# A change to a kernel

A Trainium2 kernel in raw Bass. Each change is traced through the code before it is run; then its result is given, and at the end why.

## The inputs

The reference program's inputs, by name, type and shape:

~~~text
x: float32 [4, 512, 256]
ctx_768: float32 [4, 1601, 192]
L0_attn_w_r: float32 [256, 256]
L0_attn_w_k: float32 [256, 256]
L0_attn_w_v: float32 [256, 256]
L0_attn_w_g: float32 [256, 256]
L0_attn_w_o: float32 [256, 256]
L0_attn_time_maa_k: float32 [256]
L0_attn_time_maa_v: float32 [256]
L0_attn_time_maa_r: float32 [256]
L0_attn_time_maa_g: float32 [256]
L0_attn_time_decay: float32 [16]
L0_attn_time_faaaa: float32 [16]
L0_attn_ln_g: float32 [256]
L0_attn_ln_b: float32 [256]
L0_xattn_W_d2v: float32 [256, 192]
L0_xattn_b_d2v: float32 [256]
L0_xattn_W_img: float32 [256, 256]
L0_xattn_b_img: float32 [256]
L0_xattn_W_txt: float32 [256, 256]
L0_xattn_b_txt: float32 [256]
L0_xattn_W_att0: float32 [128, 256]
L0_xattn_b_att0: float32 [128]
L0_xattn_W_att1: float32 [128, 256]
L0_xattn_b_att1: float32 [128]
L0_xattn_W_f1: float32 [1024, 512]
L0_xattn_b_f1: float32 [1024]
L0_xattn_W_f2: float32 [256, 1024]
L0_xattn_b_f2: float32 [256]
L0_ffn_Wg: float32 [256, 8]
L0_ffn_gamma: float32 [8, 256]
L0_ffn_beta: float32 [8, 256]
L0_ffn_W1: float32 [8, 256, 1024]
L0_ffn_b1: float32 [8, 1024]
L0_ffn_W2: float32 [8, 1024, 256]
L0_ffn_b2: float32 [8, 256]
L1_attn_W_qkv: float32 [768, 256]
L1_attn_b_qkv: float32 [768]
L1_attn_W_proj: float32 [256, 256]
L1_attn_b_proj: float32 [256]
L1_attn_gamma: float32 [256]
L1_attn_beta: float32 [256]
L1_xattn_Wq: float32 [256, 256]
L1_xattn_bq: float32 [256]
L1_xattn_Wk: float32 [192, 256]
L1_xattn_bk: float32 [256]
L1_xattn_Wv: float32 [192, 256]
L1_xattn_bv: float32 [256]
L1_xattn_Wo: float32 [256, 256]
L1_xattn_bo: float32 [256]
L1_ffn_wqkv: float32 [2, 256, 1536]
L1_ffn_q_scale: float32 [2, 64]
L1_ffn_k_scale: float32 [2, 64]
L1_ffn_wo: float32 [2, 512, 256]
L1_ffn_ln_g: float32 [2, 256]
L1_ffn_ln_b: float32 [2, 256]
L1_ffn_w1: float32 [2, 256, 1364]
L1_ffn_b1: float32 [2, 1364]
L1_ffn_w2: float32 [2, 682, 256]
L1_ffn_b2: float32 [2, 256]
~~~

## The kernel

This version passes the check below. Parts that the changes do not touch are left out, as marked.

~~~python
from collections import namedtuple
from contextlib import ExitStack
import numpy as np
import concourse.bass as bass
from concourse import mybir
F32 = mybir.dt.float32
BF16 = mybir.dt.bfloat16
ALU = mybir.AluOpType
ACT = mybir.ActivationFunctionType
AX = mybir.AxisListType
P = 128
B, T, D = 4, 512, 256
NTOK = B * T
TILES = NTOK // P
TPB = T // P
HALVES = D // P
# ... lines 17 to 22 left out
NE, FF = 8, 1024
H0, N0 = 16, 16
HX, NX = 8, 32
HL, NL = 8, 64
INNER = HL * NL
HID = int(D * 4 * 2 / 3)
HT = -(-HID // P)
# ... lines 30 to 41 left out
def offsets(items):
    at, n = {}, 0
    for name, width in items:
        at[name] = (n, width)
# ... lines 46 to 91 left out
    def up(self, by=1):
        self.line[1] += by
        return self.line[0], by
    def __call__(self, n):
        return self.line[0], self.base + n
    def now(self):
        return self.line[0], self.line[1]
class Use:
    def __init__(self, m, bank, signalled=True):
        self.empty = m.emptied[bank], m.uses[bank]
        m.uses[bank] += 1
        m.fills[bank] += signalled
        self.full = m.filled[bank], m.fills[bank]
        self.done = m.emptied[bank], m.uses[bank]
        self.fill = m.filled[bank], 1
        self.free = m.emptied[bank], 1
        self.ap = m.psum[:, bank, :]
        self.wide = m.psum[:, bank:bank + 2, :].rearrange("p b c -> p (b c)") if bank < 7 else None
class Machine:
# ... lines 111 to 116 left out
    def signals(self, names, first=0):
        names = names.split()
        while len(self.lines) < first + len(names):
            sem = self.ctx.enter_context(self.nc.semaphore("signal%d" % len(self.lines)))
            self.lines.append([sem, 0])
        return namedtuple("Signals", names)(*[Signal(line) for line in self.lines[first:first + len(names)]])
    def banks(self, steps, banks, signalled=True):
        return {step: Use(self, banks[n % len(banks)], signalled) for n, step in enumerate(steps)}
    def const(self, name, rows=P):
        o, w = CONST_AT[name]
        return self.consts[0:rows, o:o + w]
    def col(self, name, n=0, rows=P):
        o, _ = COL_AT[name]
        return self.cols[0:rows, o + n:o + n + 1]
# ... lines 131 to 134 left out
    steps, done = [], 0
    for n, step in enumerate(main):
        want = len(side) * (n + 1) // len(main)
        steps += [step] + side[done:want]
        done = want
# ... lines 140 to 142 left out
def ordinals(plan):
    seen, at = {}, {}
    for step in plan:
        seen[step[0]] = at[step] = seen.get(step[0], 0) + 1
    return at
def norm_dve(m, s, nth, src, dst, tiles, eps_col=0):
# ... lines 149 to 153 left out
    for i in tiles:
        v.bn_aggr(m.mv[:, i, :], m.stats[:, i, :]).then_inc(*s.variance.up())
    v.wait_ge(*s.deviation(nth))
    v.reciprocal(m.rstd[:, a:b], m.std[:, a:b]).then_inc(*s.v_step.up())
    v.wait_ge(*s.v_step.now())
    for i in tiles:
        v.tensor_scalar(dst[:, i, :], src[:, i, :], m.mv[:, i, 0:1], m.rstd[:, i:i + 1],
                        ALU.subtract, ALU.mult).then_inc(*s.normed.up())
def norm_act(m, s, nth, tiles, eps_col=0):
    act = m.nc.scalar
    a, b = tiles[0], tiles[-1] + 1
    act.wait_ge(*s.variance(len(tiles) * nth))
    act.activation(m.std[:, a:b], m.mv[:, a:b, 1], ACT.Sqrt, bias=m.eps[:, eps_col:eps_col + 1]).then_inc(*s.deviation.up())
def group(g):
    return range(TPB * g, TPB * (g + 1))
def turn_pe(m, use, src, g, h):
    pe = m.nc.tensor
    pe.wait_ge(*use.empty)
    for n in range(TPB):
        ins = pe.transpose(use.ap[:, n * P:(n + 1) * P], src[:, TPB * g + n, h * P:(h + 1) * P], m.const("ident"))
    ins.then_inc(*use.fill)
def rwkv_plan():
    def produce(b):
        return ([[("x_step", b)], [("mix", b, "r")], [("mix", b, "k")]] + [[("receptance", b, c)] for c in range(2)]
# ... lines 178 to 199 stand in the diff
    for b in range(B):
        side = finish(b - 1) if b else []
        more = produce(b + 1) if b + 1 < B else []
        plan += flat(mingle(attend(b), mingle(side, more) if b else more))
    return plan + flat(finish(B - 1))
def rwkv(m):
    nc = m.nc
    with ExitStack() as ctx:
        sb = lambda name, shape, dt=F32: ctx.enter_context(nc.sbuf_tensor(name, list(shape), dt))
        ring = lambda name, n, shape: [sb("%s%d" % (name, i), shape) for i in range(n)]
        t = {"w_" + n: sb("w_" + n, [P, HALVES, D]) for n in "rkvgo"}
        t.update(rate_row=sb("rate_row", [P, H0]), rate_col=sb("rate_col", [P, 2]),
# ... lines 212 to 231 stand in the diff
            if step[0] in kinds:
                steps.append(step)
            elif step[0] == "open" and step[2] < TPB - 1:
                steps.append(("outer",) + step[1:])
# ... lines 236 to 243 stand in the diff
        rwkv_act(m, s, t, plan, at, use)
        rwkv_pool(m, s, t, plan, at, use)
        last = [use["channels", B - 1, 0].done, use["channels", B - 1, 1].done, s.headed.now()]
        settle(m, last)
def settle(m, last):
    nc = m.nc
# ... lines 250 to 265 left out
def rwkv_pe(m, s, t, plan, at, use):
# ... lines 267 to 270 left out
    for step in plan:
        kind = step[0]
        if kind in ("receptance", "key", "gate"):
# ... lines 274 to 276 left out
            if c == 0:
                pe.wait_ge(*s.mixed(at["mix", b, name]))
# ... lines 279 to 283 left out
        elif kind in ("key_tok", "value"):
# ... lines 285 to 287 left out
            if name == "v" and pair == 0:
                pe.wait_ge(*s.mixed(at["mix", b, name]))
# ... lines 290 to 297 left out
        elif kind == "open":
# ... lines 299 to 312 left out
            if c < TPB - 1:
                u = use["outer", b, c]
                if c == 0:
                    pe.wait_ge(*use["key_tok", b, 1].done)
                    pe.wait_ge(*use["value", b, 1].done)
                pe.wait_ge(*u.empty)
                for h in range(HALVES):
                    ins = pe.matmul(u.ap[:, h * P:(h + 1) * P], t["k_tok"][b % 2][:, c, h * P:(h + 1) * P],
# ... lines 321 to 342 stand in the diff
                ins = pe.matmul(y_bank[lane:lane + 32, (q // 2) * P:(q // 2 + 1) * P], pad, masked[:, a, :],
                                start=False, stop=False, skip_group_check=True)
            ins.then_inc(*s.multiplied.up())
        elif kind == "center":
            b, h = step[1:]
            u = use[step]
            if h == 0:
                pe.wait_ge(*use["open", b, TPB - 1].done)
# ... lines 351 to 361 stand in the diff
            if pair == 0:
                pe.wait_ge(*s.gated(2 * b + 2))
                pe.wait_ge(*s.o_loaded(16))
            pe.wait_ge(*u.empty)
            for n in range(2):
                tl = 2 * pair + n
                for h in range(HALVES):
                    ins = pe.matmul(u.ap[:, n * D:(n + 1) * D], t["y_ch"][b % 2][:, h, tl * P:(tl + 1) * P],
                                    t["w_o"][:, h, :], start=h == 0, stop=h == 1)
            ins.then_inc(*u.fill)
        elif kind == "channels":
            b, = step[1:]
            pe.wait_ge(*s.normed(TPB * b + TPB))
            for h in range(HALVES):
                turn_pe(m, use["channels", b, h], m.x_tok, b, h)
def rwkv_dve(m, s, t, plan, at, use):
    v = m.nc.vector
    for n, value in enumerate((1e-5, 1e-6, 64e-5, 0.0)):
        v.memset(m.eps[:, n:n + 1], value).then_inc(*s.eps.up())
# ... lines 381 to 383 left out
    for step in plan:
        kind = step[0]
        if kind == "x_step":
            b, = step[1:]
            xs, x = t["x_step"][b % 2], m.x_ch[:, :, b * T:(b + 1) * T]
# ... lines 389 to 400 left out
                ins = v.scalar_tensor_tensor(t["mix"][n % 3][:, c, :], t["x_step"][b % 2][:, c, :], m.col("maa_" + name, c),
                                             m.x_ch[:, c, b * T:(b + 1) * T], ALU.mult, ALU.add)
            ins.then_inc(*s.mixed.up())
        elif kind == "tables":
# ... lines 405 to 408 left out
            for h in range(H0):
                v.scalar_tensor_tensor(t["wmat"][:, h, :], m.const("ident"), m.row("faaaa", h, h + 1),
                                       t["wmat"][:, h, :], ALU.mult, ALU.add).then_inc(*s.tables.up())
            v.wait_ge(*s.tables.now())
        elif kind == "receptance":
            b, c = step[1:]
            v.wait_ge(*use[step].done)
            if b > 1 and c == 0:
                v.wait_ge(*s.multiplied(4 * TPB * (b - 1)))
            v.tensor_tensor(t["r_state"][b % 2][:, c, :].rearrange("p (n t) -> p n t", t=P),
                            t["r_ch"][b % 2][:, c, :].rearrange("p (n t) -> p n t", t=P),
                            t["wquery"][:, c, :].unsqueeze(1).to_broadcast([P, TPB, P]), ALU.mult).then_inc(*s.r_state.up())
        elif kind == "key_tok":
            b, pair = step[1:]
            if b > 1 and pair == 0:
                v.wait_ge(*s.multiplied(4 * TPB * (b - 1)))
            v.wait_ge(*use[step].full)
            v.tensor_tensor(t["k_tok"][b % 2][:, 2 * pair:2 * pair + 2, :].rearrange("p s (h n) -> p s h n", n=N0),
                            use[step].ap.rearrange("p (s h n) -> p s h n", s=2, n=N0),
                            t["wkey"][:].unsqueeze(1).unsqueeze(3).to_broadcast([P, 2, H0, N0]),
                            ALU.mult).then_inc(*use[step].free)
        elif kind == "open":
            b, c = step[1:]
            if c < TPB - 1:
                u = use["outer", b, c]
                outer = t["outer"][c % 2]
                old, new = t["state"][(TPB * b + c) % 2], t["state"][(TPB * b + c + 1) % 2]
                v.wait_ge(*u.full)
                v.tensor_tensor(outer[:], u.ap[:, 0:D].rearrange("p (h v) -> p h v", v=P),
                                m.const("diag16").unsqueeze(1).to_broadcast([P, 2, P]), ALU.mult).then_inc(*u.free)
                v.wait_ge(*u.done)
                if c == 0:
                    v.wait_ge(*s.zeroed(b + 1))
                v.wait_ge(*s.state_read(TPB * b + c + 1))
                for h in range(HALVES):
                    ins = v.scalar_tensor_tensor(new[:, h, :], old[:, h, :], t["wstate"][:, h:h + 1], outer[:, h, :],
                                                 ALU.mult, ALU.add)
# ... lines 446 to 474 stand in the diff
            b, pair = step[1:]
            tile = b * TPB + 2 * pair
            x = m.x_tok[:, tile:tile + 2, :]
            v.wait_ge(*s.tok_loaded(16))
            v.wait_ge(*use[step].full)
            v.tensor_tensor(x, use[step].ap.rearrange("p (x d) -> p x d", x=2), x, ALU.add).then_inc(*use[step].free)
        elif kind == "norm":
            b, = step[1:]
            v.wait_ge(*use["project", b, 1].done)
# ... lines 484 to 489 left out
def rwkv_act(m, s, t, plan, at, use):
    act = m.nc.scalar
    act.wait_ge(*s.params(48))
    act.wait_ge(*s.eps(4))
    for step in plan:
        kind = step[0]
        if kind == "tables":
# ... lines 497 to 500 left out
            for h in range(H0):
                act.activation(t["wmat"][:, h, :], m.const("expo"), ACT.Exp, scale=t["nrate_row"][:, h:h + 1])
            for c in range(2):
                act.activation(t["wquery"][:, c, :], m.const("ramp"), ACT.Exp, scale=t["nrate_col"][:, c:c + 1])
            act.activation(t["wstate"][:], t["nrate_col"][:], ACT.Exp, scale=float(P))
            act.activation(t["wkey"][:], t["nrate_row"][:], ACT.Exp, scale=m.const("left")).then_inc(*s.decays.up())
        elif kind in ("receptance", "key", "gate"):
            b, c = step[1:]
            name, u = {"receptance": "r_ch", "key": "k_ch", "gate": "gate"}[kind], use[step]
            if b > 1 and c == 0:
                if kind == "receptance":
# ... lines 512 to 518 stand in the diff
            if kind == "gate":
                act.activation(t["gate"][b % 2][:, c, :], u.ap, ACT.Silu).then_inc(*u.free)
            else:
                act.copy(t[name][b % 2][:, c, :], u.ap).then_inc(*u.free)
        elif kind == "value":
            b, pair = step[1:]
# ... lines 525 to 527 left out
            if b > 1 and pair == 0:
                act.wait_ge(*s.multiplied(4 * TPB * (b - 1)))
            act.wait_ge(*u.full)
            for n in range(2):
                ins = act.copy(t["v_tok"][b % 2][:, 2 * pair + n, :, 0:3:2, :],
                               u.ap[:, n * D:(n + 1) * D].rearrange("p (q x c) -> p q x c", x=2, c=N0))
            ins.then_inc(*u.free)
        elif kind == "product":
            b, c, q = step[1:]
            u = use["open", b, c]
            if q == 3:
                if b > 1 and c == 0:
                    act.wait_ge(*use["project", b - 2, 1].full)
                act.wait_ge(*s.multiplied(at[step]))
                act.copy(t["y_ch"][b % 2][:, :, c * P:(c + 1) * P],
                         u.ap[:, 0:D].rearrange("p (h t) -> p h t", t=P)).then_inc(*u.free)
# ... lines 544 to 558 stand in the diff
        elif kind == "channels":
            b, = step[1:]
            u = use["channels", b, 0]
            act.wait_ge(*u.full)
            act.wait_ge(*s.mixed(4 * b + 4))
            act.copy(m.x_ch[:, 0, b * T:(b + 1) * T], u.ap).then_inc(*u.free)
def rwkv_pool(m, s, t, plan, at, use):
    g = m.nc.gpsimd
    for n in range(2):
        g.memset(t["v_tok"][n][:, :, :, 1, :], 0.0).then_inc(*s.v_zero.up())
    for step in plan:
# ... lines 570 to 575 stand in the diff
        elif kind == "heads":
            b, c, h = step[1:]
            n = at[step] - 1
            if c == 0 and h == 0:
# ... lines 580 to 588 stand in the diff
                if b:
                    g.wait_ge(*s.state_read(TPB * b - 1))
                    g.wait_ge(*s.updated((TPB - 1) * b))
                g.memset(t["state"][(TPB * b) % 2][:], 0.0).then_inc(*s.zeroed.up())
KEYS = B * S2
CHUNKS = [(b * S2 + -(-n * S2 // 4), b * S2 + -(-(n + 1) * S2 // 4)) for b in range(B) for n in range(4)]
# ... lines 595 to 599 left out
def attention_plan(layer):
    plan = [("score", layer, 0, 0), ("score", layer, 0, 1), ("exp", layer, 0)]
    for n in range(ITEMS):
        more = n + 1 < ITEMS
        plan += [("turn", layer, n, 0), ("turn", layer, n, 1), ("copy", layer, n, 0), ("copy", layer, n, 1)]
        plan += [("score", layer, n + 1, 0)] if more else []
        plan += [("later", layer, n - 1)] if n else []
        plan += [("turn", layer, n, 2), ("turn", layer, n, 3), ("copy", layer, n, 2), ("copy", layer, n, 3)]
        plan += [("score", layer, n + 1, 1), ("exp", layer, n + 1)] if more else []
        plan += [("product", layer, n)]
# ... lines 610 to 615 left out
        sb = lambda name, shape, dt=F32, ctx=outer: ctx.enter_context(nc.sbuf_tensor(name, list(shape), dt))
# ... lines 617 to 624 left out
        steps = [("peak", 3), ("spread", 3), ("sum", 0)] + [("text", g, o) for g in range(4) for o in range(HALVES)]
# ... lines 626 to 644 left out
        use = m.banks(steps, (4, 5, 6, 7))
        for part in range(2):
# ... lines 647 to 693 left out
def peak_pe(m, s, t, use, nth, slot):
    pe = m.nc.tensor
    u = use["peak", slot]
    pe.wait_ge(*s.peak(nth))
    pe.wait_ge(*u.empty)
    pe.transpose(u.ap[0:1, 0:P], t["mcols"][:, 39:40], m.const("ident")).then_inc(*u.fill)
# ... lines 700 to 703 left out
def peak_dve(m, s, t, use, slot, first, end):
# ... lines 705 to 715 left out
    v.reciprocal(t["inv"][:, sl], t["iscale"][:, sl]).then_inc(*s.scaled.up())
# ... lines 717 to 731 left out
        ins = v.tensor_scalar(t["wscale"][:, j], u.ap[:, j], 1.0 / (p * c * w), 1e-5, ALU.mult, ALU.max)
# ... lines 733 to 781 left out
    for n, (name, rows) in enumerate((("d2v", CP), ("img", P))):
# ... lines 783 to 814 left out
    for n, (name, rows) in enumerate((("d2v", CP), ("img", P), ("att0", P))):
# ... lines 816 to 833 left out
def bitnet_inputs_act(m, s, t, use):
# ... lines 835 to 839 left out
    for g in range(4):
        for o in range(HALVES):
            u = use["text", g, o]
            act.wait_ge(*u.full)
            act.activation(t["fused"][:, o, g * BANK:(g + 1) * BANK], u.ap, ACT.Identity, scale=t["s_out"][:, 4:5],
                           bias=m.col("b_txt", o)).then_inc(*u.free)
    for n, (name, rows) in enumerate((("d2v", CP), ("img", P), ("att", P))):
# ... lines 847 to 850 left out
        if n < 2:
            for c, (c0, c1) in enumerate(CHUNKS):
                for o in range(HALVES):
                    u = use[name, c, o]
                    act.wait_ge(*u.full)
                    act.activation(t["wide"][:, o, c0:c1], u.ap[:, 0:c1 - c0], ACT.Identity, scale=t["s_out"][:, n:n + 1],
                                   bias=m.col("b_" + name, o),
# ... lines 858 to 863 left out
def bitnet_attention_pe(m, s, t, use, layer, plan):
# ... lines 865 to 887 left out
    for step in plan:
        kind = step[0]
        if kind == "score":
            n, part = step[2:]
# ... lines 892 to 899 left out
        elif kind == "turn":
            n, g = step[2:]
            u = use[step]
            pe.wait_ge(*use["score", layer, n, g // 2].done)
# ... lines 904 to 920 left out
        elif kind == "later":
            n, = step[2:]
            u = use[step]
            pe.wait_ge(*use["product", layer, n].done)
            pe.wait_ge(*u.empty)
            pe.transpose(u.ap[:, 0:P], t["o_tok"][n % 2][:], m.const("ident")).then_inc(*u.fill)
# ... lines 927 to 931 left out
def bitnet_attention_dve(m, s, t, use, layer, plan):
# ... lines 933 to 950 left out
    for step in plan:
        kind = step[0]
        if kind == "score":
            n, part = step[2:]
            a, e = PARTS[part]
            v.wait_ge(*use[step].full)
            v.tensor_reduce(t["maxes"][:, n, part:part + 1], use[step].wide[:, 0:e - a], AX.X, ALU.max).then_inc(*s.v_step.up())
# ... lines 958 to 964 left out
        elif kind == "copy":
            n, g = step[2:]
            if g % 2:
                u = use["turn", layer, n, g]
                rows, cnt = (P, 4) if 4 * g + 4 <= KT else (KLAST, 1)
                if n > 1:
                    v.wait_ge(*use["product", layer, n - 2].full)
# ... lines 972 to 974 left out
        elif kind == "product":
# ... lines 976 to 978 left out
            v.wait_ge(*use["score", layer, n, 1].done)
            v.tensor_tensor(r, t["sums"][:, n, 0:1], t["sums"][:, n, 1:2], ALU.add).then_inc(*s.v_step.up())
            v.wait_ge(*s.v_step.now())
            v.reciprocal(r, r).then_inc(*s.v_step.up())
# ... lines 983 to 998 left out
def bitnet_attention_act(m, s, t, use, layer, plan):
    act = m.nc.scalar
    for c, (c0, c1) in enumerate(CHUNKS):
        u = use["keys", layer, c]
        act.wait_ge(*u.full)
        act.activation(t["keys"][:, c0:c1], u.ap[:, 0:c1 - c0], ACT.Identity, scale=t["s_out"][:, 2 + layer:3 + layer],
                       bias=m.col("b_att%d" % layer)).then_inc(*u.free)
    for step in plan:
        kind = step[0]
        if kind == "exp":
# ... lines 1009 to 1012 left out
            for part, (a, e) in enumerate(PARTS):
                u = use["score", layer, n, part]
                act.activation(t["probs"][n % 2][:, a:e], u.wide[:, 0:e - a], ACT.Exp, bias=t["nmax"][:, n, 0:1], scale=1.0 / 16.0,
                               accum_out=t["sums"][:, n, part:part + 1]).then_inc(*u.free)
        elif kind == "copy":
            n, g = step[2:]
            if g % 2 == 0:
                u = use["turn", layer, n, g]
                if n > 1:
                    act.wait_ge(*use["product", layer, n - 2].full)
                act.wait_ge(*u.full)
                act.copy(t["turned"][n % 2][:, 4 * g:4 * g + 4, :].rearrange("p a q -> p (a q)"), u.ap).then_inc(*u.free)
def bitnet_ffn_pool(m, s):
    g = m.nc.gpsimd
    g.tensor_tensor(m.x_tok[:], m.x_tok[:], m.row("b_f2").unsqueeze(1).to_broadcast([P, TILES, D]), ALU.add).then_inc(*s.biased.up())
def bitnet_ffn_pe(m, s, t, use):
    pe = m.nc.tensor
    done = 8 + 96
# ... lines 1031 to 1048 left out
    for tile in range(TILES):
# ... lines 1050 to 1056 left out
        if tile % 4 == 3 and tile > 4:
            g = tile // 4 - 1
            pe.wait_ge(*s.normed(TPB * g + TPB))
            for h in range(HALVES):
                turn_pe(m, use["channels", g, h], m.x_tok, g, h)
    pe.wait_ge(*s.normed(TILES))
# ... lines 1063 to 1115 left out
def bitnet_ffn_act(m, s, t, use):
# ... lines 1117 to 1122 left out
    for b in range(B):
        for ft in range(8):
            u = use["hidden", b, ft]
            act.wait_ge(*u.full)
            act.activation(t["hid"][:, ft, b * T:(b + 1) * T], u.ap, ACT.Relu, scale=t["s_out"][:, 5:6],
                           bias=t["hbias"][:, ft, b:b + 1]).then_inc(*u.free)
# ... lines 1129 to 1141 left out
PAIRS = 2
SLOT = 2 * P
SLOTS = PAIRS * NTOK // SLOT + NE - 1
# ... lines 1145 to 1149 left out
    plan = [("turn", 0)]
# ... lines 1151 to 1167 left out
        sb = lambda name, shape, dt=F32: ctx.enter_context(nc.sbuf_tensor(name, list(shape), dt))
# ... lines 1169 to 1177 left out
        raw, rows = sb("moe_raw", [P, 2 * 1024]), sb("moe_rows", [P, TILES, D])
        quarter = lambda a, n, dt=F32: a.rearrange("p (n c) -> p n c", c=BANK)[:, n, :].rearrange("p (a c) -> p a c", c=SLOT)
        flat_rows = rows[:].rearrange("p t d -> p (t d)")
        t.update(raw=[raw[:, 0:1024], raw[:, 1024:2048], m.x_ch[:, 1, 0:1024], m.x_ch[:, 1, 1024:2048]],
                 hat=rows, value=[quarter(raw[:], n) for n in range(2)], act=[quarter(raw[:], 2 + n) for n in range(2)],
                 x_in=[quarter(flat_rows, n) for n in range(3)], y_out=[quarter(flat_rows, 3 + n) for n in range(2)],
                 gates=flat_rows[0:NE, 5 * BANK:6 * BANK],
                 x=[flat_rows[:, (6 + n) * BANK:(7 + n) * BANK].bitcast(BF16).rearrange("p (x h c) -> p x h c", x=2, h=HALVES)
                    for n in range(2)],
# ... lines 1187 to 1193 left out
        plan = slots_plan()
        steps = [("gate",), ("place",)] + [p for p in plan]
        steps += [("channels", g, h) for g in range(B) for h in range(HALVES)]
        use = m.banks(steps, tuple(range(8)))
# ... lines 1198 to 1203 left out
def piece(t, p):
    e, part = divmod(p, 4)
# ... lines 1206 to 1221 left out
def experts_sp(m, s, moved, t, use, plan):
# ... lines 1223 to 1225 left out
    for p in range(PIECES):
        e, part = divmod(p, 4)
# ... lines 1228 to 1246 left out
    for step in plan:
        kind, j = step[:2]
# ... lines 1249 to 1265 left out
    before, every = t["seen"][0][:, EARLY - 1:EARLY + TILES - 1, :], t["seen"][0][:, EARLY + TILES - 1, :]
# ... lines 1267 to 1276 left out
    for step in plan:
        kind, j = step[:2]
# ... lines 1279 to 1330 left out
def experts_dve(m, s, moved, t, use, plan):
# ... lines 1332 to 1339 left out
    shape, n = [P, TILES, NE, NE], TILES * NE * NE
# ... lines 1341 to 1357 left out
    now = [a[:, EARLY:, :] for a in seen]
# ... lines 1359 to 1384 left out
    spread = m.x_ch[:, 0, 1024:1024 + PAIRS * TILES * NE].rearrange("p (k t e) -> p k t e", k=PAIRS, e=NE)
# ... lines 1386 to 1403 left out
    for name, width in (("gamma", HALVES), ("beta", HALVES), ("b1", 8)):
        o, _ = COL_AT["moe_" + name]
        every = m.cols[:, o:o + NE * width].rearrange("p (e f) -> p f e", f=width)
        shape = [P, SLOTS, width, NE]
# ... lines 1408 to 1434 left out
    for step in plan:
        kind, j = step[:2]
# ... lines 1437 to 1469 left out
def experts_act(m, s, t, use, plan):
# ... lines 1471 to 1485 left out
    for step in plan:
        kind, j = step[:2]
        u = use[step]
        if kind == "turn":
# ... lines 1490 to 1492 left out
            for h in range(HALVES):
                ins = act.activation(t["value"][j % 2][:, h, :], u.ap[:, h * SLOT:(h + 1) * SLOT], ACT.Identity,
                                     scale=t["gamma"][:, j, h:h + 1], bias=t["beta"][:, j, h:h + 1])
# ... lines 1496 to 1546 left out
CV = P + 8
def linear_plan():
    plan = [("inputs", 0)]
# ... lines 1550 to 1564 left out
def linear_attention(m, kept):
    nc = m.nc
    with ExitStack() as ctx:
        sb = lambda name, shape, dt=F32: ctx.enter_context(nc.sbuf_tensor(name, list(shape), dt))
        ring = lambda name, n, shape: [sb("%s%d" % (name, i), shape) for i in range(n)]
        t = dict(wqkv=sb("la_wqkv", [P, HALVES, 3 * D]), wproj=sb("la_wproj", [P, HALVES, D]), q=ring("la_q", 2, [P, HALVES, T]),
                 low=ring("la_min", 2, [P, BANK]), kv=ring("la_kv", 2, [P, 2 * D]), k_phi=ring("la_k", 2, [P, TPB, D]),
                 v_tok=ring("la_v", 2, [P, TPB, HALVES, P + 1]), kvd=ring("la_kvd", 2, [P, HALVES, CV]), den=ring("la_den", 2, [P, H0]),
                 o_tok=ring("la_o", 2, [P, TPB, D]), o_ch=ring("la_oc", 2, [P, HALVES, T]),
                 rg=ring("la_rg", 2, [P, HALVES, T]), **kept)
        t.update(w_f=sb("xa_w_f", [P, 4, D]), ctx_f=sb("xa_ctx_f", [P, 2, S2]), c_high=sb("xa_c_high", [P, S2 + 1], BF16),
                 c_low=sb("xa_c_low", [P, S2 + 1], BF16), c_both=sb("xa_c_both", [P, S2 + 1], BF16),
                 k_hl=[sb("xa_k_hl%d" % n, [P, 2, S2], BF16)[:] for n in range(2)])
# ... lines 1578 to 1580 left out
        plan = linear_plan()
        norms = [p for p in plan if p[0] in ("project", "close")]
        nth = {p: n + 1 for n, p in enumerate(norms)}
        steps = []
        for step in plan:
# ... lines 1586 to 1594 left out
        use = m.banks(steps, (4, 5, 6, 7))
        use.update(m.banks([p for p in plan if p[0] in ("keys", "value")], (0, 2)))
# ... lines 1597 to 1603 left out
def linear_sp(m, s, t, use, plan):
# ... lines 1605 to 1613 left out
    for step in plan:
        kind, b = step[0], step[-1]
        if kind == "regroup":
            oc = t["o_ch"][b % 2]
# ... lines 1618 to 1650 left out
    for step in plan:
        kind, b = step[0], step[-1]
        if kind in PREPARED:
# ... lines 1654 to 1715 left out
    for step in plan:
        kind, b = step[0], step[-1]
        if kind in PREPARED:
# ... lines 1719 to 1746 left out
                v.tensor_tensor(kvd[:, h, 0:P], u.ap[:, o:o + P], m.const("diag16"), ALU.mult)
                ins = v.tensor_scalar(kvd[:, h, P:CV], m.const("head16"), u.ap[:, o + P:o + P + 1], None, ALU.mult)
# ... lines 1749 to 1793 left out
def linear_act(m, s, t, use, plan, nth):
    act = m.nc.scalar
    act.wait_ge(*s.ones(2))
    for step in plan:
        kind, b = step[0], step[-1]
        if kind in PREPARED:
# ... lines 1800 to 1816 left out
        elif kind == "regroup":
            oc = t["o_ch"][b % 2]
# ... lines 1819 to 1824 left out
        elif kind in ("project", "close"):
# ... lines 1826 to 1833 left out
    for step in plan:
        kind, b = step[0], step[-1]
# ... lines 1836 to 1850 left out
    pe, kind = m.nc.tensor, step[0]
# ... lines 1852 to 1877 left out
    v, kind = m.nc.vector, step[0]
    if kind == "weights":
        for n, (src, high, low, rows) in enumerate(weight_parts(t)):
# ... lines 1881 to 1894 left out
        u, k, rows = use[step], min(2, KT - kt0), keys_of(kt0)
# ... lines 1896 to 1901 left out
    act, kind = m.nc.scalar, step[0]
    if kind == "weights":
        act.wait_ge(*s.xw_loaded(16 * 6))
        for src, high, low, rows in weight_parts(t):
# ... lines 1906 to 1952 left out
    plan = asked(0) + [("parts", B - 1), ("context", B - 1)] + asked(1) + mingle(rest, maxima[:lead])
# ... lines 1954 to 1962 left out
    done = 0
# ... lines 1964 to 1973 left out
        done = max(done, upto)
    return plan
def cross_attention(m, kept):
    nc = m.nc
    with ExitStack() as ctx:
        sb = lambda name, shape, dt=F32: ctx.enter_context(nc.sbuf_tensor(name, list(shape), dt))
# ... lines 1980 to 1987 left out
        at = 0
        def take(n, shape, dt=F32):
# ... lines 1990 to 1998 left out
        t.update(exps=take(EXPS, (HU, T)), o_tok=take(2, (TPB, D)), o_ch=take(1, (HALVES, T))[0])
        with ExitStack() as pctx:
            at = 0
# ... lines 2002 to 2009 left out
        plan = cross_plan()
        wide, use = [], {}
# ... lines 2012 to 2050 left out
    for step in plan:
        kind = step[0]
# ... lines 2053 to 2077 left out
def cross_pe(m, s, t, use, plan):
    pe = m.nc.tensor
    for step in plan:
        kind = step[0]
# ... lines 2082 to 2092 left out
        elif kind in PREPARED:
            prepare_pe(m, s, t, use, step, AHEAD)
        elif kind == "maximum":
            n, a, qt, part = step[1:]
# ... lines 2097 to 2179 left out
def cross_dve(m, s, t, use, plan):
# ... lines 2181 to 2184 left out
    for step in plan:
        kind = step[0]
        if kind in PREPARED:
# ... lines 2188 to 2193 left out
        elif kind == "maximum":
            n, a, qt, part = step[1:]
# ... lines 2196 to 2261 left out
    for step in plan:
        kind = step[0]
        if kind in PREPARED:
# ... lines 2265 to 2326 left out
    for step in plan:
        kind = step[0]
# ... lines 2329 to 2356 left out
HALF = NL // 2
FULL = (HT - 1) * P
def windowed_plan():
    def project(u):
        steps = [("project", u, w, which) for w in range(WU) for which in range(3)]
# ... lines 2362 to 2365 left out
        steps = []
# ... lines 2367 to 2371 left out
    plan = [("split", 0)] + project(0) + rotate(0) + project(1)
# ... lines 2373 to 2387 left out
def windowed(m):
    nc = m.nc
    outer = m.signals("kept w1_loaded stored", first=60)
# ... lines 2391 to 2399 left out
        sb = lambda name, shape, dt=F32: ctx.enter_context(nc.sbuf_tensor(name + "_l%d" % layer, list(shape), dt))
# ... lines 2401 to 2411 left out
        plan = windowed_plan()
# ... lines 2413 to 2447 left out
def attention_pe(m, s, t, use, plan):
    pe = m.nc.tensor
    for step in plan:
# ... lines 2451 to 2504 left out
        elif kind == "combine":
# ... lines 2506 to 2511 left out
            for p in range(4):
                for kk in range(a, 2):
                    at = w - 1 + kk
# ... lines 2515 to 2529 left out
def attention_dve(m, s, t, use, plan, layer, outer):
# ... lines 2531 to 2539 left out
    for n, name in ((0, "q_scale"), (2, "k_scale")):
        scale = m.row(name, layer * NL, (layer + 1) * NL)
        wide = lambda a, w: a.unsqueeze(1).to_broadcast([P, TPB, w])
# ... lines 2543 to 2617 left out
def flip_out(m, t, use, u, w, turn):
    n, a = WU * u + w, alone(u, w)
    engine = (m.nc.scalar, m.nc.vector)[turn]
    copy = (m.nc.scalar.copy, m.nc.vector.tensor_copy)[turn]
# ... lines 2622 to 2628 left out
def attention_act(m, s, t, use, plan):
# ... lines 2630 to 2633 left out
    for step in plan:
# ... lines 2635 to 2678 left out
        elif kind == "softmax":
# ... lines 2680 to 2686 left out
            for x in range(2):
                act.wait_ge(*s.peaks(2 * n + x + 1))
                for i in range(4 * x, 4 * x + 4):
                    ins = act.activation(t["p"][n % 2][:, i, lo:2 * P], scores[:, i, :], ACT.Exp, bias=t["peak"][n % 2][:, i:i + 1],
                                         scale=8.0, accum_out=t["total"][n % 2][:, i:i + 1])
# ... lines 2692 to 2702 left out
def attention_pool(m, s, t, use, plan):
    g = m.nc.gpsimd
    heads3 = lambda a: a.rearrange("p (h c) -> p h c", c=NL)
    for step in plan:
# ... lines 2707 to 2714 left out
        elif kind == "rotate":
# ... lines 2716 to 2719 left out
            wide = lambda a: a.unsqueeze(1).to_broadcast([P, HL, HALF])
# ... lines 2721 to 2891 left out
def ffn_act(m, s, t, use, plan, layer, outer):
    act = m.nc.scalar
    for step in plan:
# ... lines 2895 to 2907 left out
        elif kind == "transpose":
            for h in range(HALVES):
# ... lines 2910 to 2913 left out
                act.activation(t["value"][n % 3][:], u.ap, ACT.Identity, scale=m.col("lg", 2 * layer + h),
                               bias=m.col("lb", 2 * layer + h)).then_inc(*u.free)
# ... lines 2916 to 2966 left out
def build(nc, dram):
    dram["kept"] = nc.dram_tensor("kept", (P, TILES, D), F32, kind="Internal").ap()
# ... lines 2969 to 2973 left out
    with ExitStack() as ctx:
# ... lines 2975 to 2985 left out
        with ExitStack() as both:
            kept = dict(v=[both.enter_context(nc.sbuf_tensor("xa_values%d" % n, [P, KT, HX, VC], F32)) for n in range(AHEAD)],
# ... lines 2988 to 3044 left out
~~~

## The check

Each version is built for the chip and then run in the instruction-level simulator with its race detector on. The run must end, and the outputs must be finite and agree with the reference within bounds. A version can fail by a data race, a semaphore race, a deadlock, NaN or inf, wrong values, a read of memory that it has not written, or a refusal by the build. The simulator fills memory that was never written with NaN and refuses most reads of bytes that still belong to an earlier tile.

## Change 1, to the kernel above

~~~diff
--- before.py
+++ after.py
@@ -178,22 +178,17 @@
                 + [[("mix", b, "v")]] + [[("key", b, c)] for c in range(2)] + [[("key_tok", b, n)] for n in range(2)]
                 + [[("mix", b, "g")]] + [[("value", b, n)] for n in range(2)] + [[("gate", b, c)] for c in range(2)])
     def attend(b):
+        products = lambda n: [("product", b, n // 2, 2 * (n % 2) + x) for x in range(2)]
         steps = []
-        for n in range(4 * TPB):
-            c, q = divmod(n, 4)
-            step = [("heads", b, 0, 0)] if n == 0 else []
-            if q % 2 == 0 and n < 4 * TPB - 2:
-                step.append(("heads", b, (n + 2) // 4, (n + 2) % 4 // 2))
-            if q == 0:
-                step.append(("open", b, c))
-            step.append(("score", b, c, q))
-            if n > 1:
-                step.append(("product", b, (n - 2) // 4, (n - 2) % 4))
-            steps.append(step)
-        return steps + [[("product", b, TPB - 1, 2), ("product", b, TPB - 1, 3)]]
+        for n in range(2 * TPB):
+            steps.append([("heads", b, k // 2, k % 2) for k in ((0, 1) if n == 0 else (n + 1,)) if k < 2 * TPB]
+                         + [("score", b, n // 2, n % 2)])
+            if n:
+                steps.append([("open", b, n // 2)] * (n % 2) + products(n - 1))
+        return steps + [products(2 * TPB - 1)]
     def finish(b):
-        return ([[("center", b, h)] for h in range(2)] + [[("variance", b, h)] for h in range(2)]
-                + [[("invert", b, h, n)] for h in range(2) for n in range(2)] + [[("gated", b, h)] for h in range(2)]
+        return ([[("center", b, h)] for h in range(2)] + [[("variance", b)], [("invert", b)]]
+                + [[("spread", b, h)] for h in range(2)] + [[("gated", b, h)] for h in range(2)]
                 + [[("project", b, n)] for n in range(2)] + [[("norm", b)], [], [], [("channels", b)]])
     first = produce(0)
     plan = flat(first[0:3]) + [("tables",)] + flat(first[3:])
@@ -212,20 +207,20 @@
                  nrate_row=sb("nrate_row", [P, H0]), nrate_col=sb("nrate_col", [P, 2]),
                  wmat=sb("decay_mask", [P, H0, P]), wkey=sb("key_decay", [P, H0]),
                  wquery=sb("query_decay", [P, 2, P]), wstate=sb("state_decay", [P, 2]))
-        for name, n, shape in (("x_step", 2, [P, HALVES, T]), ("mix", 3, [P, HALVES, T]), ("r_heads", 3, [P, 8, P]),
+        for name, n, shape in (("x_step", 2, [P, HALVES, T]), ("mix", 3, [P, HALVES, T]), ("r_heads", 3, [P, 4, P]),
                                ("r_state", 2, [P, HALVES, T]), ("r_ch", 2, [P, HALVES, T]), ("k_ch", 2, [P, HALVES, T]),
                                ("gate", 2, [P, HALVES, T]), ("k_tok", 2, [P, TPB, D]),
-                               ("v_tok", 2, [P, TPB, H0 // 2, 3, N0]), ("a_masked", 3, [P, 4, P]),
+                               ("v_tok", 2, [P, TPB, H0 // 2, 3, N0]), ("a_masked", 4, [P, 4, P]),
                                ("state", 2, [P, HALVES, P]), ("outer", 2, [P, HALVES, P]), ("y_ch", 2, [P, HALVES, T])):
             t[name] = ring(name, n, shape)
-        t.update(sq=sb("sq_ch", [P, HALVES, T]), std=sb("g_std", [P, HALVES, T]))
+        t.update(sq=sb("sq_ch", [P, HALVES, T]), std=sb("g_std", [P, TPB * H0]), wide=sb("g_wide", [P, TPB * D]), head4=sb("head_of_half", [P, 4]))
         plan = rwkv_plan()
         at = ordinals(plan)
         s = m.signals("params eps r_loaded k_loaded v_loaded g_loaded o_loaded x0_loaded x1_loaded x2_loaded x3_loaded tok_loaded stepped mixed rates nrates "
                       "decays masks tables v_zero headed r_state zeroed state_read updated v_step multiplied "
-                      "squared inverted gated added variance deviation normed")
+                      "squared halved inverted widened gated added variance deviation normed")
         general = [("receptance", 2), ("key", 2), ("key_tok", 2), ("value", 2), ("gate", 2), ("center", 1),
-                   ("variance", 1), ("project", 1), ("outer", 1)]
+                   ("variance", 1), ("spread", 1), ("project", 1), ("outer", 1)]
         kinds = {k for k, _ in general}
         steps = []
         for step in plan:
@@ -236,8 +231,8 @@
             elif step[0] == "channels":
                 steps += [step + (h,) for h in range(2)]
         use = m.banks(steps, (5, 6, 7))
-        use.update(m.banks([p for p in plan if p[0] == "score"], (0, 1, 2)))
-        use.update(m.banks([p for p in plan if p[0] == "open"], (3, 4), signalled=False))
+        use.update(m.banks([p + (x,) for p in plan if p[0] == "score" for x in range(2)], (0, 1, 2, 3)))
+        use.update(m.banks([p for p in plan if p[0] == "open"], (4,), signalled=False))
         rwkv_sp(m, s, t)
         rwkv_pe(m, s, t, plan, at, use)
         rwkv_dve(m, s, t, plan, at, use)
@@ -321,22 +316,23 @@
                                     t["v_tok"][b % 2][:, c, 4 * h:4 * h + 4, 0:3:2, :], start=True, stop=True)
                 ins.then_inc(*u.fill)
         elif kind == "score":
-            b, c, q = step[1:]
-            h, u = q // 2, use[step]
+            b, c, h = step[1:]
             nth = at["heads", b, c, h]
-            if c == 0 and q == 0:
+            if (c, h) == (0, 0):
                 pe.wait_ge(*use["key", b, 1].done)
-            if q % 2 == 0:
-                pe.wait_ge(*s.headed(nth))
-            pe.wait_ge(*u.empty)
-            pe.matmul(u.ap, t["k_ch"][b % 2][:, h, c * P:(c + 1) * P],
-                      t["r_heads"][(nth - 1) % 3][:, 4 * (q % 2):4 * (q % 2) + 4, :], start=True, stop=True).then_inc(*u.fill)
+            pe.wait_ge(*s.headed(nth))
+            for x in range(2):
+                pe.wait_ge(*use[step + (x,)].empty)
+            for x in range(2):
+                u, rows = use[step + (x,)], slice(x * P // 2, (x + 1) * P // 2)
+                pe.matmul(u.ap, t["k_ch"][b % 2][rows, h, c * P:(c + 1) * P], t["r_heads"][(nth - 1) % 3][rows, :, :],
+                          start=True, stop=True).then_inc(*u.fill)
         elif kind == "product":
             b, c, q = step[1:]
             y_bank = use["open", b, c].ap
-            masked = t["a_masked"][(at["score", b, c, q] - 1) % 3]
-            pe.wait_ge(*use["score", b, c, q].done)
-            for a in range(4):
+            masked = t["a_masked"][(2 * (at["score", b, c, q // 2] - 1) + q % 2) % 4]
+            pe.wait_ge(*use["score", b, c, q // 2, q % 2].done)
+            for a in (0, 2, 1, 3):
                 p, x = divmod(4 * q + a, 2)
                 lane = 32 * (p % 4)
                 pad = t["v_tok"][b % 2][:, c, p, x:x + 2, :].rearrange("p x c -> p (x c)")
@@ -351,11 +347,24 @@
             pe.wait_ge(*u.empty)
             pe.matmul(u.ap, m.const("diag16"), t["y_ch"][b % 2][:, h, :], start=True, stop=True).then_inc(*u.fill)
         elif kind == "variance":
+            b, = step[1:]
+            u = use[step]
+            pe.wait_ge(*s.squared(2 * b + 2))
+            pe.wait_ge(*u.empty)
+            for n in range(TPB):
+                for h in range(HALVES):
+                    ins = pe.matmul(u.ap[:, n * H0 + 8 * h:n * H0 + 8 * h + 8], t["sq"][:, h, n * P:(n + 1) * P], m.const("head16"),
+                                    start=True, stop=True)
+            ins.then_inc(*u.fill)
+        elif kind == "spread":
             b, h = step[1:]
             u = use[step]
-            pe.wait_ge(*s.squared(at["center", b, h]))
+            pe.wait_ge(*s.widened(b + 1))
             pe.wait_ge(*u.empty)
-            pe.matmul(u.ap, m.const("diag16"), t["sq"][:, h, :], start=True, stop=True).then_inc(*u.fill)
+            for n in range(TPB):
+                ins = pe.matmul(u.ap[:, n * P:(n + 1) * P], t["wide"][:, n * D + h * P:n * D + (h + 1) * P], m.const("ident"),
+                                start=True, stop=True)
+            ins.then_inc(*u.fill)
         elif kind == "project":
             b, pair = step[1:]
             u = use[step]
@@ -446,29 +455,30 @@
                 ins.then_inc(*s.updated.up())
                 v.wait_ge(*s.updated.now())
         elif kind == "score":
-            b, c, q = step[1:]
-            u, n = use[step], at[step] - 1
-            if n > 2:
-                v.wait_ge(*s.multiplied(n - 2))
-            v.wait_ge(*u.full)
-            v.tensor_tensor(t["a_masked"][n % 3][:], u.ap.rearrange("p (a t) -> p a t", t=P),
-                            t["wmat"][:, 4 * q:4 * q + 4, :], ALU.mult).then_inc(*u.free)
+            b, c, h = step[1:]
+            for x in range(2):
+                u, n, q = use[step + (x,)], 2 * (at[step] - 1) + x, 2 * h + x
+                if n > 3:
+                    v.wait_ge(*s.multiplied(n - 3))
+                v.wait_ge(*u.full)
+                v.tensor_tensor(t["a_masked"][n % 4][:], u.ap.rearrange("p (a t) -> p a t", t=P),
+                                t["wmat"][:, 4 * q:4 * q + 4, :], ALU.mult).then_inc(*u.free)
         elif kind == "center":
             b, h = step[1:]
             y, u = t["y_ch"][b % 2][:, h, :], use[step]
             v.wait_ge(*u.full)
             v.scalar_tensor_tensor(y, u.ap, -1.0 / N0, y, ALU.mult, ALU.add).then_inc(*u.free)
         elif kind == "invert":
-            b, h, n = step[1:]
-            part = t["std"][:, h, n * T // 2:(n + 1) * T // 2]
-            v.wait_ge(*use["variance", b, h].done)
-            v.reciprocal(part, part).then_inc(*s.inverted.up())
+            b, = step[1:]
+            v.wait_ge(*use["variance", b].done)
+            v.reciprocal(t["std"][:], t["std"][:]).then_inc(*s.inverted.up())
         elif kind == "gated":
             b, h = step[1:]
+            u = use["spread", b, h]
             y = t["y_ch"][b % 2][:, h, :]
-            v.wait_ge(*s.inverted(4 * b + 2 * h + 2))
-            v.scalar_tensor_tensor(y, y, m.col("ln_g", h), t["std"][:, h, :], ALU.mult, ALU.mult).then_inc(*s.v_step.up())
-            v.wait_ge(*s.v_step.now())
+            v.wait_ge(*u.full)
+            v.scalar_tensor_tensor(y, u.ap, m.col("ln_g", h), y, ALU.mult, ALU.mult).then_inc(*u.free)
+            v.wait_ge(*u.done)
             v.wait_ge(*use["gate", b, 1].done)
             v.scalar_tensor_tensor(y, y, m.col("ln_b", h), t["gate"][b % 2][:, h, :], ALU.add, ALU.mult).then_inc(*s.gated.up())
         elif kind == "project":
@@ -512,7 +522,8 @@
                     act.wait_ge(*s.headed(8 * (b - 1)))
                     act.wait_ge(*s.r_state(2 * (b - 1)))
                 elif kind == "key":
-                    act.wait_ge(*use["score", b - 2, TPB - 1, 3].full)
+                    for x in range(2):
+                        act.wait_ge(*use["score", b - 2, TPB - 1, 1, x].full)
                 else:
                     act.wait_ge(*s.gated(2 * (b - 1)))
             act.wait_ge(*u.full)
@@ -544,15 +555,21 @@
         elif kind == "center":
             b, h = step[1:]
             act.wait_ge(*use[step].done)
-            if b:
-                act.wait_ge(*use["variance", b - 1, h].full)
+            if b and h == 0:
+                act.wait_ge(*use["variance", b - 1].full)
             act.activation(t["sq"][:, h, :], t["y_ch"][b % 2][:, h, :], ACT.Square).then_inc(*s.squared.up())
         elif kind == "variance":
-            b, h = step[1:]
+            b, = step[1:]
+            act.wait_ge(*use[step].full)
+            act.activation(t["std"][:], use[step].ap[:, 0:TPB * H0], ACT.Sqrt, scale=1.0 / N0, bias=m.eps[:, 2:3]).then_inc(*use[step].free)
+        elif kind == "invert":
+            b, = step[1:]
             if b:
-                act.wait_ge(*s.gated(2 * (b - 1) + h + 1))
-            act.wait_ge(*use[step].full)
-            act.activation(t["std"][:, h, :], use[step].ap, ACT.Sqrt, scale=1.0 / N0, bias=m.eps[:, 2:3]).then_inc(*use[step].free)
+                for h in range(HALVES):
+                    act.wait_ge(*use["spread", b - 1, h].full)
+            act.wait_ge(*s.inverted(b + 1))
+            act.copy(t["wide"][:].rearrange("p (a c) -> p a c", c=N0),
+                     t["std"][:].unsqueeze(2).to_broadcast([P, TPB * H0, N0])).then_inc(*s.widened.up())
         elif kind == "norm":
             b, = step[1:]
             norm_act(m, s, b + 1, group(b))
@@ -570,6 +587,8 @@
         kind = step[0]
         if kind == "tables":
             g.wait_ge(*s.params(48))
+            g.tensor_tensor(t["head4"][:], m.const("head16")[:, 0:4], m.const("head16")[:, 4:8], ALU.add).then_inc(*s.halved.up())
+            g.wait_ge(*s.halved.now())
             g.wait_ge(*s.decays(1))
             g.tensor_tensor(t["wmat"][:], t["wmat"][:], m.const("later").unsqueeze(1).to_broadcast([P, H0, P]),
                             ALU.mult).then_inc(*s.masks.up())
@@ -580,9 +599,10 @@
                 g.wait_ge(*use["receptance", b, 1].done)
             if n > 2:
                 ob, oc = divmod((n - 3) // 2, TPB)
-                g.wait_ge(*use["score", ob, oc, 2 * ((n - 3) % 2) + 1].full)
-            g.tensor_tensor(t["r_heads"][n % 3][:], t["r_ch"][b % 2][:, h, c * P:(c + 1) * P].unsqueeze(1).to_broadcast([P, 8, P]),
-                            m.const("head16").unsqueeze(2).to_broadcast([P, 8, P]), ALU.mult).then_inc(*s.headed.up())
+                for x in range(2):
+                    g.wait_ge(*use["score", ob, oc, (n - 3) % 2, x].full)
+            g.tensor_tensor(t["r_heads"][n % 3][:], t["r_ch"][b % 2][:, h, c * P:(c + 1) * P].unsqueeze(1).to_broadcast([P, 4, P]),
+                            t["head4"][:].unsqueeze(2).to_broadcast([P, 4, P]), ALU.mult).then_inc(*s.headed.up())
         elif kind == "open":
             b, c = step[1:]
             if c == 0:
~~~

### Trace

1. Hunks in order.
   - Plan: `attend` now has 2*TPB = 8 passes plus a tail. Score steps cover a half, and products come in pairs. `finish` gets one variance, one invert, two `spread`, then two `gated`.
   - Buffers: `r_heads` has 4 heads wide, `a_masked` has 4 slots, `std` is [P, 64], and `g_wide` and `head4` are new. Signals `halved` and `widened` are added, and `spread` joins the general uses.
   - Banks: scores take 0 to 3, open takes 4 only, general uses keep 5, 6, 7.
   - PE: score is two matmuls over 64 rows each. Product order is (0, 2, 1, 3). Variance is eight small matmuls, and spread is four transposing matmuls.
   - DVE: score loops over x, invert works on the small `std`, and `gated` reads the spread bank and frees it.
   - ACT: key, center, variance and invert waits change, and a copy into `wide` is added.
   - Pool: `head4` is built, and `heads` waits on both score banks.

2. Are the attend steps ordered? n=0: heads (0,0), (0,1), score (0,0). n=1: heads (1,0), score (0,1), open 0, products (0,0), (0,1). n=2: heads (1,1), score (1,0), products (0,2), (0,3). n=3: heads (2,0), score (1,1), open 1, products (1,0), (1,1). n=7: no heads, score (3,1), open 3, products (3,0), (3,1). Tail: products (3,2), (3,3). Open 1 follows product (0,3), whose ACT copy frees bank 4. One bank suffices for that order.

3. Are the split scores right? `head4[p, j]` is 1 when (p//16) mod 4 is j. Rows 0:64 give heads 0 to 3 and rows 64:128 give heads 4 to 7, matching `wmat[:, 4*q:4*q+4]` with q = 2h+x. Operands start at partitions 0 and 64. The Trainium skill's PSUM page makes two row tiles writing one bank a collision; here x=0 and x=1 go to banks 0, 1, then 2, 3, and a reuse waits on `empty`. `head4` is read on Pool after `s.halved.now()`.

4. `a_masked`: entry n=4 waits `multiplied(1)`, which is product 0, the last reader of slot 0. PE picks (2*(at-1) + q%2) % 4, the same slot, after that use's `done`. It closes. Pool's entry n=3 overwrites `r_heads` slot 0 after both (0,0,0,x) fills, both readers.

5. Variance layout: column n*16 + 8h + j holds token sums for head 8h+j. Each matmul starts its own group, and none accumulates over another. ACT reads the 64 columns with scale 1/16. `wide` index a*16+c becomes n*256 + h*128 + channel, which is what spread slices. The matmul with ident transposes it to channels by tokens. Values match.

6. `std` reuse: ACT variance(b) waits on a PE fill that follows PE spread(b-1), which waited `widened(b)`, so the ACT copy out of `std` is complete. DVE's reciprocal was complete before that copy. `sq` is guarded by the variance(b-1) fill.

7. The new feature in bank life: every old general use was freed by a consumer at its own step. The spread use is freed at a later step:
   `v.scalar_tensor_tensor(y, u.ap, ..., y, ALU.mult, ALU.mult).then_inc(*u.free)` under `gated`. Can some PE step between spread(b,0) and gated(b,0) need that bank? The plan has to be written out.

8. Inner mingle for b=1: `finish(0)` has 2+2+2+2+2+4 = 14 entries and `produce(2)` has 3+2+1+2+2+1+2+2 = 15. With want = 15*(n+1)//14, one produce entry follows each finish entry until the last, which gets two. Result, 29 entries: center0, x_step, center1, mix r, variance, mix k, invert, receptance0, spread0, receptance1, spread1, mix v, gated0, key0, gated1, key1, project0, and so on. (The `def` line of `mingle` is left out; the call with attend first and the body's `main`, `side` give this reading.)

9. Outer mingle: 9 attend entries A0 to A8, want = 29*(n+1)//9 = 3, 6, 9, 12, 16, ... The plan is:
   - A0; center0, x_step, center1
   - A1 (open 0); mix r, variance, mix k
   - A2; invert, receptance0, spread0
   - A3 (open 1); receptance1, spread1, mix v
   - A4; gated0, key0, gated1, key1
   - A5 and on.

10. General uses in that order: center0, center1, outer 0, variance, receptance0, spread0, outer 1, receptance1, spread1, key0. `use = m.banks(steps, (5, 6, 7))` assigns by n % 3. Spread0 at index k is followed by outer 1 (k+1), receptance1 (k+2) and spread1 (k+3). Spread1 therefore falls on the same bank as spread0, whatever the phase of the ring.

11. PE at spread(0,1) runs `pe.wait_ge(*u.empty)`, which needs the free of spread(0,0). Only DVE at gated(0,0) gives it. Can DVE reach gated(0,0)? Its queue before that holds receptance1, mix v and then A4. A4 is n=4: heads (2,1), score (1,2,0), products (1,1,2), (1,1,3). DVE's score step does `v.wait_ge(*u.full)` on use score (1,2,0,0). That fill comes from PE's score (1,2,0), which stands in A4, after spread(0,1) on PE's queue.

12. Is there an escape? The score's `full` counts fills of its own bank, and the target includes this use, so earlier fills do not satisfy it. `emptied` for the shared general bank counts one free per use, with the target including spread(0,0). ACT has no spread branch, and Pool frees nothing. PE waits on DVE's gated(0,0), and DVE waits on PE's score (1,2,0). The cycle is closed.

13. Elsewhere: in block b=3 there is no produce, spread0 and spread1 are adjacent, and gated0 comes after A4 with no third general use between, so that block is clean. Block b=2 has the same pattern as b=1. The b=1 stall comes first, and no earlier step in b=0 contains a spread.

14. Weighing: scores, masks, variance layout and buffer reuse hold. The stall in step 11 follows from queue order alone and occurs on every schedule. No race, bad value or illegal operand was found ahead of it. The forecast is a deadlock in the second batch's block, PE at spread(0,1) and DVE at score (1,2,0).

Verdict before the run: it deadlocks (chance of passing: 4 in 100).

### Result

The version deadlocked.

~~~text
DeadlockException: Deadlock detected!
simulate(): machine quiescent with 27 timeline(s) still parked — deadlock:
  Core 0: ACT waits for PE, PE waits for ACT.
  Core 0: ACT is stuck at I-1696 (TensorCopy, kernel.py:533): ba
~~~

## Trying a fix

Step 11 found this stall. By a recount, line 533 is ACT's `act.copy(t[name]...)`, here key0 of b=2, queued behind PE's spread(0,1). "PE waits for ACT" likely reflects the shared `emptied` semaphore, whose missing free is DVE's at gated(0,0). The message is cut after "ba".

~~~diff
--- before.py
+++ after.py
@@ -189,5 +189,5 @@
     def finish(b):
         return ([[("center", b, h)] for h in range(2)] + [[("variance", b)], [("invert", b)]]
-                + [[("spread", b, h)] for h in range(2)] + [[("gated", b, h)] for h in range(2)]
+                + [[("spread", b, h), ("gated", b, h)] for h in range(2)]
                 + [[("project", b, n)] for n in range(2)] + [[("norm", b)], [], [], [("channels", b)]])
     first = produce(0)
~~~

One plan entry now holds a spread and its gated step, so no mingling can put another step between them: DVE frees the bank before PE meets any later general use. Uses and frees keep their counts, and gated steps keep their order. The risk is the new interleaving, since `finish` has two entries fewer, and a race or wrong value that the stall had hidden. The waits printed for `std`, `sq`, `wide` and `a_masked` still close. Chance of passing: 86 in 100.

The patched version passed the check.

The run confirms that the stall is gone and that no other fault hid behind it in this check; a chip was not tried. The patch cures the fault and gives up the room for other steps between a spread and its gated step. By a recount of the plan, two entries per half, in the order spread, gated, would also do (not run). "DVE frees the bank before PE meets any later general use" is false: PE may arrive first and wait at `empty`. What holds is that DVE queues the free ahead of its later steps.

## Why change 1 failed

The deciding rule comes from the code: a bank's free must not stand in its consumer's queue behind a wait for a fill that PE queues after that bank's next use. Before the change every general use was freed at its own step. A chip would hang too: the Trainium skill's TensorE page makes VectorE strict FIFO, and PE's matmuls stay in order (not run).

The trace in hindsight. The verdict was right. Step 2 does not say that score and open/products are appended as separate entries, and step 9 counts them as one: its "9 attend entries" are 16 (8+7+1), and its "want" of "3, 6, 9, 12, 16" is 1, 3, 5, 7, 9. Step 10's "outer 1 (k+1), receptance1 (k+2)" is reversed; spread1 stays at k+3. Step 11 puts products (1,1,2), (1,1,3) in score (1,2,0)'s entry; they follow key(2,0). Step 13's "spread0 and spread1 are adjacent" is false: outer(3,1) lies between, though that block stays clean. Step 8 rested on the left-out `def` line of `mingle`; the stuck line fits its reading.

To carry over. When a bank's release moves to a later plan step than its fill, write out the mingled plan with the true number of entries, and check that the next use of that bank on PE does not precede a fill that the releasing engine must first wait for.
